# A change to a kernel

A Trainium2 kernel in raw Bass. Each change is traced through the code before it is run; then its result is given, and at the end why.

## The inputs

From the reference program:

~~~python
kernel_name = 'mk_seq_preln_d1_jaxref_r8_dae108'
_drawn_inputs = setup_inputs
def setup_inputs(seed: int=0):
    np.random.seed(seed)
    _w = jnp.asarray
    def _L0_attn_setup():
        import jax, jax.numpy as jnp
        import numpy as np
        HIDDEN = 512
        HEADS = 32
        D_K = HIDDEN // HEADS
        key = jax.random.key(seed)
        ks = jax.random.split(key, 5)
        scale = 1.0 / np.sqrt(HIDDEN)
        x = jax.random.normal(ks[0], (2, 256, HIDDEN), dtype=jnp.float32)
        w_q = jax.random.uniform(ks[1], (HIDDEN, HIDDEN), jnp.float32, -scale, scale)
        w_k = jax.random.uniform(ks[2], (HIDDEN, HIDDEN), jnp.float32, -scale, scale)
        w_v = jax.random.uniform(ks[3], (HIDDEN, HIDDEN), jnp.float32, -scale, scale)
        w_o = jax.random.uniform(ks[4], (HIDDEN, HIDDEN), jnp.float32, -scale, scale)
        return {'x': x, 'w_q': w_q, 'w_k': w_k, 'w_v': w_v, 'w_o': w_o}
    _L0_attn_in = _L0_attn_setup()
    def _L0_ffn_setup():
        import jax, jax.numpy as jnp
        import numpy as np
        H, F, E, K = (512, 800, 8, 2)
        B, S = (1, 64)
        key = jax.random.key(seed)
        k0, k1, k2, k3, k4 = jax.random.split(key, 5)
        x = jax.random.normal(k0, (B, S, H), dtype=jnp.float32)
        gate_w = jax.random.normal(k1, (E, H), dtype=jnp.float32) * 0.02
        w1 = jax.random.normal(k2, (E, F, H), dtype=jnp.float32) * 0.02
        w3 = jax.random.normal(k3, (E, F, H), dtype=jnp.float32) * 0.02
        w2 = jax.random.normal(k4, (E, H, F), dtype=jnp.float32) * 0.02
        return {'x': x, 'gate_w': gate_w, 'w1': w1, 'w2': w2, 'w3': w3}
    _L0_ffn_in = _L0_ffn_setup()
    _d = {'L0_attn_x': _L0_attn_in['x'], 'L0_attn_w_q': _L0_attn_in['w_q'], 'L0_attn_w_k': _L0_attn_in['w_k'], 'L0_attn_w_v': _L0_attn_in['w_v'], 'L0_attn_w_o': _L0_attn_in['w_o'], 'L0_ffn_gate_w': _L0_ffn_in['gate_w'], 'L0_ffn_w1': _L0_ffn_in['w1'], 'L0_ffn_w2': _L0_ffn_in['w2'], 'L0_ffn_w3': _L0_ffn_in['w3']}
    _x0 = _d['L0_attn_x']
    _d['L0_attn_x'] = jax.random.normal(jax.random.fold_in(jax.random.key(seed), 1), (2, 512, 512), dtype=_x0.dtype)
    del _x0
    return _d
def setup_inputs(seed=0):
    import zlib
    import numpy as np
    out = dict(_drawn_inputs(seed))
    spreads = {}
    factors = {'L0_attn_w_q': 5.831,
     'L0_attn_w_k': 4.907,
     'L0_attn_w_v': 3.023,
     'L0_attn_w_o': 3.0,
     'L0_ffn_gate_w': 3.956,
     'L0_ffn_w1': 3.502,
     'L0_ffn_w2': 3.421,
     'L0_ffn_w3': 3.413}
    for name, (base, spread) in spreads.items():
        noise = np.random.default_rng([zlib.crc32(name.encode()), seed]).standard_normal(out[name].shape)
        drawn = base * np.exp(spread * noise) if base else spread * noise
        out[name] = jnp.asarray(drawn.astype(out[name].dtype))
    for name, factor in factors.items():
        out[name] = (out[name] * factor).astype(out[name].dtype)
    return out
~~~

## The kernel

This version passes the check below. Parts that the changes do not touch are left out, as marked.

~~~python
import concourse.bass as bass
from concourse import mybir
from contextlib import ExitStack
P = 128
B, S, HID = 2, 512, 512
NH, D = 32, 16
T = B * S
NT = T // P
TPB = S // P
HC = HID // P
E, F, TOPK = 8, 800, 2
FC = -(-F // P)
# ... lines 13 to 32 left out
FILL = {57: (0, 0, 2), 58: (0, 2, 3), 59: (0, 3, 4), 60: (1, 0, 1), 61: (1, 1, 2), 62: (1, 2, 3), 63: (1, 3, 4)}
MORE_AT = SUBS * LAST + 2
NSUB = MORE_AT + 2 * EXTRA
UNIT = 2 * HC * P
TUNIT = 2 * HC * FTAIL
NU = FC
LOADS = ((0, 2), (2, 4), (4, NU))
W13 = (FC - 1) * UNIT + TUNIT
PARTS = 3
EPS = 1e-5
def moe_layer(nc: bass.Bass, x, wq, wk, wv, wo, gw, w13, w2, w2t, out):
    f32, f32r, bf16 = mybir.dt.float32, mybir.dt.float32r, mybir.dt.bfloat16
    fp16 = mybir.dt.float16
    i32, u32 = mybir.dt.int32, mybir.dt.uint32
    ALU, ACT, AX = mybir.AluOpType, mybir.ActivationFunctionType, mybir.AxisListType
    xn2_dram = nc.dram_tensor("xn2_rows", [1 + T, HID], f32, kind="Internal").ap()
    ctx = ExitStack()
    with ctx:
        def sem(name):
            return ctx.enter_context(nc.semaphore(name))
        def sb(c, name, shape, dt=f32):
            return c.enter_context(nc.sbuf_tensor(name, shape, dt))
        ident = sb(ctx, "ident", [P, P])
        idle_b = sb(ctx, "idle_b", [P, 2 * P], bf16)
        ones_b = sb(ctx, "ones_b", [P, P], bf16)
        before_b = sb(ctx, "before_b", [P, P], bf16)
        stats = sb(ctx, "stats", [P, NT, 6])
        aggr = sb(ctx, "aggr", [P, NT, 2])
        rstd = sb(ctx, "rstd", [P, NT])
        neg_max = sb(ctx, "neg_max", [P, 2, 4 * GH])
        max_rows = sb(ctx, "max_rows", [4 * GH, 2, P], f32r)
        e_of = sb(ctx, "e_of", [P, NT, E])
        e_before = sb(ctx, "e_before", [P, E, E])
        tile_of = sb(ctx, "tile_of", [P, E, E])
        sub_of = sb(ctx, "sub_of", [P, NSUB])
        full_at = sb(ctx, "full_at", [P, E, SUBS])
# ... lines 69 to 74 stand in the diff
        dump_1 = sb(ctx, "dump_1", [P, NSUB])
        gw_pad = sb(ctx, "gw_pad", [P, HC, 32])
        chunk_sum = sb(ctx, "chunk_sum", [P, E])
        proj = ExitStack()
        q_hi = sb(proj, "q_hi", [P, NT, S], f32r)
        q_lo = sb(proj, "q_lo", [P, NT, S], f32r)
        k_hi = sb(proj, "k_hi", [P, NT, S], f32r)
        k_lo = sb(proj, "k_lo", [P, NT, S], f32r)
        o_all = q_hi[:, :, :].bitcast(f32)
        wo_sb = q_lo[:, 0:HC, :].bitcast(f32)
        w_raw = [t[:, HC:2 * HC, :].bitcast(f32) for t in (q_lo, k_lo, k_hi)]
        att = ExitStack()
        q_shape, k_shape = [P, 4, S], [P, 4, S]
        q0 = sb(att, "q_stack0", q_shape, f32r)
        k0 = sb(att, "k_stack0", k_shape, f32r)
        v_ones = sb(att, "v_ones", [P, NT, NH, D, 2])
        sum_rec = sb(att, "sum_rec", [P, 2, GH * S // P])
        rec_row = sb(att, "rec_row", [P, S])
        pro = ExitStack()
        w_hi, w_lo = zip(*((sb(pro, f"w{n}_hi", [P, HC, HID], f32r), sb(pro, f"w{n}_lo", [P, HC, HID], f32r))
                           for n in "qkv"))
        pro.close()
        q1 = sb(att, "q_stack1", q_shape, f32r)
        k1 = sb(att, "k_stack1", k_shape, f32r)
        q2 = sb(att, "q_stack2", q_shape, f32r)
        k2 = sb(att, "k_stack2", k_shape, f32r)
        q3 = sb(att, "q_stack3", q_shape, f32r)
        k3 = sb(att, "k_stack3", k_shape, f32r)
        qs, ks = (q0, q1, q2, q3), (k0, k1, k2, k3)
        pro = ExitStack()
        x_sb = sb(pro, "x_sb", [P, NT, HID])
        xnT_hi = sb(pro, "xnT_hi", [P, HC, S], f32r)
        xnT_lo = sb(pro, "xnT_lo", [P, HC, S], f32r)
        pro.close()
        probs_t = sb(att, "probs_t", [P, 2, GH, S])
        o_raw = sb(att, "o_raw", [P, 2, S])
# ... lines 111 to 163 left out
        first = sb(ctx, "first", [P, E])
# ... lines 165 to 172 left out
        sub_0 = sb(ctx, "sub_0", [P, NT])
        row_0 = sb(ctx, "row_0", [P, NT])
        row_hot_0 = sb(ctx, "row_hot_0", [P, NT, P], bf16)
        token_of_0 = sb(ctx, "token_of_0", [P, NT, 2], fp16)
# ... lines 177 to 200 left out
        ps_m = ctx.enter_context(nc.psum_tensor("ps_m", [P, 512], f32))
# ... lines 202 to 215 left out
        s_const = sem("s_const")
        s_dve = sem("s_dve")
# ... lines 218 to 224 left out
        s_ones = sem("s_ones")
        s_sn = sem("s_sn")
        s_mx = sem("s_mx")
        s_mt = sem("s_mt")
        s_mr = sem("s_mr")
        s_st = sem("s_st")
        s_ex = sem("s_ex")
        s_pv = sem("s_pv")
        s_or = sem("s_or")
        s_so = [sem(f"s_so{r}") for r in range(2)]
        s_rc = sem("s_rc")
        s_rb = sem("s_rb")
        s_sh = sem("s_sh")
        s_on = sem("s_on")
        s_oc = [sem(f"s_oc{r}") for r in range(2)]
        s_zero, s_zt = sem("s_zero"), sem("s_zt")
        s_tail = sem("s_tail")
        s_init = sem("s_init")
        s_rows = sem("s_rows")
        s_rank_0, s_hot_0, s_inv_0 = (sem(n) for n in ("s_rank_0", "s_hot_0", "s_inv_0"))
        s_sorted, s_xt_0, s_xh_0, s_xl_0 = (sem(n) for n in ("s_sorted", "s_xt_0", "s_xh_0", "s_xl_0"))
        s_hot, s_inv, s_where = sem("s_hot"), sem("s_inv"), sem("s_where")
        s_heavy, s_invw, s_weight = sem("s_heavy"), sem("s_invw"), sem("s_weight")
        s_op, s_res, s_xn2, s_t2, s_t2e, s_lg = (sem(n) for n in ("s_op", "s_res", "s_xn2", "s_t2", "s_t2e", "s_lg"))
        s_lsh, s_lex, s_pick, s_rank, s_slot = (sem(n) for n in ("s_lsh", "s_lex", "s_pick", "s_rank", "s_slot"))
        s_w13 = [sem(f"s_w13_{q}") for q in range(len(LOADS))]
        s_w2 = sem("s_w2")
        s_hi13, s_lo13 = sem("s_hi13"), sem("s_lo13")
        s_hi2 = sem("s_hi2")
        s_lo2 = [sem(f"s_lo2_{h}") for h in range(3)]
        s_xg = [sem(f"s_xg{m}") for m in range(SUBS)]
        s_xt, s_xh, s_xl = (sem(n) for n in ("s_xt", "s_xh", "s_xl"))
        s_ug, s_up, s_silu, s_act = (sem(n) for n in ("s_ug", "s_up", "s_silu", "s_act"))
        s_ah, s_al = (sem(n) for n in ("s_ah", "s_al"))
        s_tail_lo, s_tail_sum = sem("s_tail_lo"), sem("s_tail_sum")
        s_down, s_yt, s_yr, s_ye = (sem(n) for n in ("s_down", "s_yt", "s_yr", "s_ye"))
# ... lines 261 to 267 stand in the diff
                jobs += [("t", b, i) for i in range(TPB)]
            jobs += [(kind, b, i) for kind in "qk" for i in range(HC)]
            if b == 0:
                jobs += [("v", 0, 0), ("v", 0, 1), ("t", 1, 0), ("v", 0, 2), ("t", 1, 1), ("v", 0, 3),
                         ("t", 1, 2), ("t", 1, 3)]
            else:
                jobs += [("v", b, i) for i in range(TPB)]
        n_of = {j: n for n, j in enumerate(jobs)}
        a_count = [n + 1 for n in range(len(jobs))]
        d_count, c = [], 0
        for j in jobs:
            c += j[0] in "tqk"
            d_count.append(c)
        nj = len(jobs) // B
        bank_of = [n % NB for n in range(nj)] + [(0, 1, 2, 3, 6)[n % 5] for n in range(nj)]
        job_bank = [banks[k] for k in bank_of]
        early = [divmod(n, 4 * TPB) for n in range(8 * TPB)]
        between = [[early.pop(0) for _ in range(0 if n < TPB - 1 else 2 + n % 2) if early] for n in range(nj)]
        def job_read(eng, n):
            if jobs[n][0] in "tqk":
                eng.wait_ge(s_jd, d_count[n])
            eng.wait_ge(s_ja, a_count[n])
        def head_at(g, j, rows):
            at, slot, row = (g // 2) % RING, 2 * (g % 2) + j // 2, HALF * (j % 2)
            return [t[at][row:row + rows, slot, :] for t in (qs, ks)]
        def scores_at(u2):
            pair, par = divmod(u2, 2)
            slot, qt = divmod(pair, TPB)
            return 2 * slot + par, qt, par * 2 * TPB + slot * TPB + qt
        turns = []
        for s in range(-2, NG):
            lead = 2 if s < 0 else 7
            turns += [(s + 2, u2) for u2 in range(lead)]
            turns += [(s + 1, "maxima")] * (s + 1 >= 0)
            turns += [(s + 2, u2) for u2 in range(lead, 4 * TPB)]
        turns = [t for t in turns if t[0] < NG]
# ... lines 304 to 364 left out
        def _(sp):
# ... lines 366 to 455 left out
            def load2(e, cond):
                sp.dma_start(w2_sb[:, 0:FC - 1, :].rearrange("p c f -> p (c f)"),
                             w2[bass.ds(e, 1), :, :].rearrange("a p n -> (a p) n"), cond=cond).then_inc(s_w2, 16)
                sp.dma_start(w2_sb[0:STACK, FC - 1, :],
                             w2t[bass.ds(e, 1), :, :].broadcast_to([3, FTAIL, HID]), cond=cond).then_inc(s_w2, 16)
# ... lines 461 to 473 left out
                load13(q, 0, None)
            for b in range(B):
                sp.wait_ge(s_xn2, TPB * (b + 1))
                sp.dma_start(xn2_dram[1:1 + T, :].rearrange("(n p) h -> p n h", p=P)[:, b * TPB:(b + 1) * TPB, :],
                             xn2[:, b * TPB:(b + 1) * TPB, :]).then_inc(s_rows, 16)
            for m in range(subs_of(0)):
                sp.wait_ge(s_xg[m], 16)
            sp.wait_ge(s_tail, 1)
            load2(0, None)
            sp.wait_ge(s_slot, 1)
            for i in range(1, E):
                ahead(i)
            n = tiles_taken(sp)
            with sp.Fori(E, MT) as i:
                with sp.If(i < n):
                    ahead(i)
        @block.gpsimd
        def _(pool):
            pool.memset(idle_b[:, :], 1.0).then_inc(s_idle, 1)
            pool.memset(ident[:, :], 0.0).then_inc(s_zero, 1)
            pool.memset(before_b[:, :], 1.0).then_inc(s_zero, 1)
            pool.memset(rec_row[:, :], 0.0).then_inc(s_zero, 1)
            pool.wait_ge(s_zero, 3)
            pool.affine_select(out=ident[:, :], in_=ident[:, :], compare_op=ALU.not_equal, fill=1.0,
                               base=0, pattern=[[-1, P]], channel_multiplier=1).then_inc(s_const, 1)
            pool.affine_select(out=before_b[:, :], in_=before_b[:, :], compare_op=ALU.is_gt, fill=0.0,
                               base=0, pattern=[[1, P]], channel_multiplier=-1).then_inc(s_const, 1)
            pool.memset(ones_b[:, :], 1.0).then_inc(s_const, 1)
            pool.wait_ge(s_xn, TPB)
            pool.memset(v_ones[:, :, :, :, 1], 1.0).then_inc(s_const, 1)
            def prepare(r):
                pool.memset(ks[r][:, :, :].bitcast(f32), 1.0).then_inc(s_ones, 1)
            prepare(0)
            pool.iota(e_of[:, :, :], pattern=[[0, NT], [1, E]], base=0, channel_multiplier=0,
                      allow_small_or_imprecise_dtypes=True).then_inc(s_const, 1)
# ... lines 509 to 514 stand in the diff
            pool.iota(full_at[:, :, :], pattern=[[0, E], [CAP_MORE, SUBS]], base=0, channel_multiplier=0,
                      allow_small_or_imprecise_dtypes=True).then_inc(s_const, 1)
            pool.iota(key_bias[:, 1:E], pattern=[[-1, E - 1]], base=E - 1, channel_multiplier=0,
                      allow_small_or_imprecise_dtypes=True).then_inc(s_const, 1)
            pool.memset(key_bias[:, 0:1], float(2 * E * T)).then_inc(s_const, 1)
            pool.memset(cap_bias[:, 1:E], float(CAP + STEP)).then_inc(s_const, 1)
            pool.memset(cap_bias[:, 0:1], float(CAP_0)).then_inc(s_const, 1)
            pool.iota(token_parts[:, 0, :, :], pattern=[[0, TOPK], [P, NT]], base=0, channel_multiplier=0,
                      allow_small_or_imprecise_dtypes=True).then_inc(s_const, 1)
            pool.iota(token_parts[:, 1, :, :], pattern=[[0, TOPK], [0, NT]], base=1, channel_multiplier=1,
                      allow_small_or_imprecise_dtypes=True).then_inc(s_const, 1)
            pool.iota(dump_1[:, 0:SUBS * LAST].rearrange("p (t m) -> p t m", m=SUBS), pattern=[[0, LAST], [P, SUBS]],
                      base=T + 1, channel_multiplier=1, allow_small_or_imprecise_dtypes=True).then_inc(s_const, 1)
            pool.iota(dump_1[:, SUBS * LAST:NSUB].rearrange("p (t m) -> p t m", m=2), pattern=[[0, EXTRA + 1], [P, 2]],
                      base=T + 1, channel_multiplier=1, allow_small_or_imprecise_dtypes=True).then_inc(s_const, 1)
            pool.memset(gw_pad[:, :, :], 0.0).then_inc(s_gz, 1)
            pool.memset(e_before[:, :, :], 1.0).then_inc(s_zt, 1)
            pool.wait_ge(s_zt, 1)
            pool.affine_select(out=e_before[:, :, :], in_=e_before[:, :, :], compare_op=ALU.is_gt, fill=0.0,
                               base=0, pattern=[[1, E], [-1, E]], channel_multiplier=0).then_inc(s_const, 1)
            pool.wait_ge(s_job, n_of["q", 1, HC - 1] + 1)
            prepare(1)
            pool.wait_ge(s_job, n_of["k", 1, HC - 1] + 1)
            prepare(2)
            pool.wait_ge(s_job, len(jobs))
            prepare(3)
            for g in range(NG - 1):
                pool.wait_ge(s_sh, g + 1)
                if g >= 2:
                    pool.wait_ge(s_oc[g % 2], 16 * (g // 2))
                pool.tensor_tensor(o_norm[:, g % 2, :], o_raw[:, g % 2, :], rec_all[:, :],
                                   ALU.mult).then_inc(s_on, 1)
                if g == 10:
                    pool.wait_ge(s_wo, 16)
                    for c in range(HC):
                        pool.tensor_copy(wo_hi[:, c, :], wo_sb[:, c, :]).then_inc(s_woh, 1)
                    for c in range(HC):
                        pool.wait_ge(s_woh, c + 1)
                        pool.tensor_tensor(wo_lo[:, c, :], wo_sb[:, c, :], wo_hi[:, c, :].bitcast(f32),
                                           ALU.subtract).then_inc(s_wol, 1)
                if g % 2 == 1:
# ... lines 556 to 560 left out
                    pool.tensor_tensor(o_lo[:, c, :], o_all[:, c, :], o_hi[:, c, :].bitcast(f32),
                                       ALU.subtract).then_inc(s_ol, 1)
# ... lines 563 to 570 left out
            def rows_in(i, count):
# ... lines 572 to 574 left out
                pool.tensor_tensor(carrier[:, SUBS:], dump_1[:, 0:1], dump_1[:, 0:1], ALU.add)
                gather(from_now, i)
            def add_rows(i, count):
# ... lines 578 to 580 left out
                for m in range(n):
                    rows = rows_of_sub(i, m)
                    pool.wait_ge(s_ye, subs_ahead(i) + m + 1)
                    pool.tensor_tensor(carrier[:, m:m + 1], dump_1[:, 0:1], dump_1[:, 0:1], ALU.add)
                    pool.indirect_dma_start(
                        out=out[:, :], out_offset=bass.IndirectOffsetOnAxis(ap=to_now[0:rows, m:m + 1], axis=0),
                        in_=y_sb[0:rows, m, :], in_offset=None, compute_op=ALU.add).then_inc(s_add[m], 16)
# ... lines 588 to 595 left out
            pool.tensor_tensor(carrier[:, SUBS:], dump_1[:, 0:1], dump_1[:, 0:1], ALU.add).then_inc(s_sent, 1)
# ... lines 597 to 616 left out
        def _(pe):
# ... lines 618 to 677 left out
            for n, (kind, b, i) in enumerate(jobs):
                if n == 0:
                    pe.wait_ge(s_idle, 1)
                    keep_warm(job_bank[NB - 1], 40)
                    pe.wait_ge(s_const, 1)
# ... lines 683 to 692 left out
                else:
                    which = "qkv".index(kind)
                    at = slice(i * P, (i + 1) * P)
                    opening = kind == "q" and (b, i) in ((0, 0), (0, 1), (1, 0))
                    if opening:
# ... lines 698 to 701 left out
                    for c in range(0 if opening else HC):
# ... lines 703 to 718 left out
            pe.wait_ge(s_const, N_CONST)
# ... lines 720 to 794 left out
                                     start=(c == 0), stop=(c == HC - 1))
                return last
            projection(2, 0, HC)
            projection(3, 0, HC)
            pe.wait_ge(s_ex, UNITS * NG)
            project(ps4[:, 0, :], TPB, 0, HC - 1)
            project(ps4[:, 1, :], TPB + 1, 0, HC - 1)
            for t in range(3):
                turned(t)
            project(ps4[:, 2, :], TPB + 2, 0, HC - 1)
            for n in range(3):
                project(ps4[:, n, :], TPB + n, HC - 1, HC)
            project(ps4[:, 3, :], TPB + 3, 0, HC)
            turned(3)
            turned(4)
            pe.wait_ge(s_or, NG)
            keep_warm(ps_o, 4)
            turned(5)
            chunk_logits(0, 0, TPB)
            keep_warm(ps_o, 4)
            turned(6)
            summed(0, 0, TPB)
            chunk_logits(1, TPB, NT - 1)
            turned(7)
            summed(1, TPB, NT - 1)
            logits(NT - 1).then_inc(s_lg, 1)
            keep_warm(ps4[:, 0, :], 10)
            pe.wait_ge(s_pick, 1)
            pk = picks[:, :, :].rearrange("p t e -> p (t e)")
            for d in range(1, NT):
                pe.matmul(ps_m[:, d * E:NT * E], ones_b[:, :], pk[:, 0:(NT - d) * E],
                          start=(d == 1), stop=False, skip_group_check=True)
            pe.matmul(ps_m[:, 0:NT * E], before_b[:, :], pk, start=False, stop=True,
                      skip_group_check=True).then_inc(s_rank_0, 1)
            for t in range(NT):
                last = pe.matmul(ps2[:, 0, 0:E], ones_b[:, :], pk[:, t * E:(t + 1) * E],
# ... lines 831 to 838 stand in the diff
            keep_warm(ps4[:, 1, :], 40)
            def slots():
                for k in range(TOPK):
                    pe.wait_ge(s_hot, k + 1)
                    for t in range(NT):
                        last = pe.matmul(ps2[:, 0, 0:NSUB], row_hot[:, k, t, :], token_of[:, k, t, :],
                                         start=(k == 0 and t == 0), stop=(k == TOPK - 1 and t == NT - 1))
                last.then_inc(s_inv, 1)
            def slot_weights():
                for k in range(TOPK):
                    pe.wait_ge(s_heavy, k + 1)
                    for t in range(NT):
                        last = pe.matmul(ps_m[:, 0:PARTS * NSUB], row_hot[:, k, t, :],
                                         weight_of[:, k, t, :, :].rearrange("p a m -> p (a m)"),
                                         start=(k == 0 and t == 0), stop=(k == TOPK - 1 and t == NT - 1))
                last.then_inc(s_invw, 1)
            def rows_in(i, m):
                rows = rows_of_sub(i, m)
                pe.wait_ge(s_xg[m], 16 * (landed(i, m) + 1))
                if not isinstance(i, int):
                    pe.wait_ge(s_ye, subs_ahead(i))
                if not (isinstance(i, int) and i == 0):
                    pe.wait_ge(s_xl, subs_ahead(i) + max(m - 1, 0))
                for c in range(HC):
                    last = pe.transpose(rows_bank(i, m)[:, c * P:c * P + rows], xg[0:rows, m, c * P:(c + 1) * P],
                                        ident[0:rows, 0:rows])
                last.then_inc(s_xt, 1)
            def up(i):
                cap = cap_of(i)
                first = isinstance(i, int) and i == 0
                second = isinstance(i, int) and i == 1
                if first:
                    pe.wait_ge(s_xl, 1)
                    pe.wait_ge(s_xl_0, 1)
# ... lines 873 to 879 stand in the diff
                    if u == 1 and isinstance(i, int) and not first and not by_rows(i - 1):
                        rows_out(i - 1)
                    pe.wait_ge(s_lo13, NU * i + u + 1)
                    if u == 0 and not first:
                        pe.wait_ge(s_act, NU * i)
                    at, size = unit_at(u)
                    wide = size // (2 * HC)
                    pair = 2 * (u % 2)
                    if u < NU - 1:
                        for half, done in ((0, s_ug), (1, s_up)):
                            if u >= 2:
                                pe.wait_ge((s_silu, s_act)[half], NU * i + u - 1)
                            for c in range(HC):
                                if first and u == half == 0 and c == HC // 2:
                                    pe.wait_ge(s_xl, subs_of(0))
                                w = slice(at + (half * HC + c) * wide, at + (half * HC + c + 1) * wide)
                                last = three(ps4[:, pair + half, 0:cap], w13_hi[:, w], w13_lo[:, w], xgT_hi[:, c, 0:cap],
                                             xgT_lo[:, c, 0:cap], c == 0, c == HC - 1)
                            last.then_inc(done, 1)
                    else:
                        pe.wait_ge(s_silu, NU * i + u - 1)
                        for c in range(HC):
                            pe.matmul(ps4[:, pair, 0:cap], tail_w[:, c, :, :].rearrange("p a n -> p (a n)"),
                                      xgT_hi[:, c, 0:cap], start=(c == 0), stop=(c == HC - 1), skip_group_check=True)
                        for c in range(HC):
                            last = pe.matmul(ps4[0:2 * wide, pair, 0:cap], tail_w[:, c, 0, :], xgT_lo[:, c, 0:cap],
                                             start=False, stop=(c == HC - 1), skip_group_check=True)
                        last.then_inc(s_up, 1)
            def rows_out(i):
                pe.wait_ge(s_yt, HC * (thirds(i) + 1))
                for m in range(subs_of(i)):
                    rows = rows_of_sub(i, m)
                    for h in range(HC):
                        last = pe.transpose(y_bank(i, m)[0:rows, h * P:(h + 1) * P], yT[:, h, m * P:m * P + rows],
                                            ident[:, :])
                    last.then_inc(s_yr, 1)
            def down(i, h):
                first = isinstance(i, int) and i == 0
                if h >= 2:
                    pe.wait_ge(s_yt, HC * thirds(i) + h - 1)
                elif not first:
# ... lines 921 to 991 left out
        def _(a):
# ... lines 993 to 1056 left out
            def split13(i, u):
                first = isinstance(i, int) and i == 0
                a.wait_ge(s_w13[min(u // 2, len(LOADS) - 1)], 16 * (i + 1))
                if not first:
# ... lines 1061 to 1092 left out
            def silu(i, u, cap):
                first = isinstance(i, int) and i == 0
# ... lines 1095 to 1101 left out
                elif not first:
# ... lines 1103 to 1196 left out
        def _(v):
            chain, norms = [0], [0]
            def link(ins):
                chain[0] += 1
                ins.then_inc(s_dve, 1)
                v.wait_ge(s_dve, chain[0])
# ... lines 1203 to 1206 left out
            def variance(t0, t1):
# ... lines 1208 to 1210 left out
                v.tensor_scalar(rstd[:, t0:t1], aggr[:, t0:t1, 1], EPS, None, ALU.add).then_inc(s_var, 1)
            def scaled(to, x, t0, t1, done):
# ... lines 1213 to 1215 left out
                for t in range(t0, t1):
                    v.tensor_scalar(to[:, t, :], x[:, t, :], aggr[:, t, 0:1], rstd[:, t:t + 1],
                                    ALU.subtract, ALU.mult).then_inc(done, 1)
            def weights(which):
                v.wait_ge(s_wh, which + 1)
                at = slice(P if which == 0 else 0, HID)
                v.tensor_tensor(w_lo[which][:, :, at], w_raw[which][:, :, at], w_hi[which][:, :, at].bitcast(f32),
                                ALU.subtract).then_inc(s_wl, 1)
# ... lines 1224 to 1236 left out
            v.tensor_tensor(w_lo[0][:, :, 0:P], w_raw[0][:, :, 0:P], w_hi[0][:, :, 0:P].bitcast(f32),
                            ALU.subtract).then_inc(s_wql, 1)
            scaled(x_sb, x_sb, 2, TPB, s_xn)
            for n, (kind, b, i) in enumerate(jobs):
# ... lines 1241 to 1248 left out
                if kind == "t":
                    v.wait_ge(s_ja, a_count[n])
                    at = slice(i * P, (i + 1) * P)
                    v.tensor_tensor(xnT_lo[:, :, at], job_bank[n].rearrange("p (c t) -> p c t", c=HC),
                                    xnT_hi[:, :, at].bitcast(f32), ALU.subtract).then_inc(s_jd, 1)
                elif kind in "qk":
                    hi, lo = (q_hi, q_lo) if kind == "q" else (k_hi, k_lo)
                    v.wait_ge(s_ja, a_count[n])
                    v.tensor_tensor(lo[:, b * HC + i, :], job_bank[n], hi[:, b * HC + i, :].bitcast(f32),
                                    ALU.subtract).then_inc(s_jd, 1)
# ... lines 1259 to 1261 left out
            def residual(t):
# ... lines 1263 to 1265 left out
                v.tensor_tensor(x1[:, t, :], o, x1[:, t, :], ALU.add).then_inc(s_res, 1)
# ... lines 1267 to 1298 left out
            v.tensor_tensor(o_norm[:, (NG - 1) % 2, :], o_raw[:, (NG - 1) % 2, :], rec_all[:, :],
                            ALU.mult).then_inc(s_on, 1)
# ... lines 1301 to 1305 left out
            v.tensor_tensor(o_lo[:, NG // 2 - 1, :], o_all[:, NG // 2 - 1, :], o_hi[:, NG // 2 - 1, :].bitcast(f32),
                            ALU.subtract).then_inc(s_endl, 1)
# ... lines 1308 to 1311 left out
                    scaled(xn2, x1, t - 1, t, s_xn2)
                spread_x1(t, t + 1)
            scaled(xn2, x1, NT - 1, NT, s_xn2)
            v.wait_ge(s_const, N_CONST)
            wide = lambda a: a.unsqueeze(2).broadcast_to([P, NT, E])
            def split13(i, u):
                v.wait_ge(s_hi13, NU * i + u + 1)
                if not (isinstance(i, int) and i == 0):
                    v.wait_ge(s_up, NU * (i - 1) + u + 1)
                at = slice(unit_at(u)[0], sum(unit_at(u)))
                if u < NU - 1:
                    v.tensor_tensor(w13_lo[:, at], w13_sb[:, at], w13_hi[:, at].bitcast(f32),
                                    ALU.subtract).then_inc(s_lo13, 1)
                else:
                    v.tensor_tensor(tail_w[:, :, 1, :], w13_sb[:, at].rearrange("p (c n) -> p c n", c=HC),
                                    tail_w[:, :, 0, :].bitcast(f32), ALU.subtract).then_inc(s_lo13, 1)
            for n, tiles in enumerate((range(TPB), range(TPB, NT - 1), range(NT - 1, NT))):
                if n == 1:
                    split13(0, 0)
                v.wait_ge(s_lg, n + 1)
                lg = lg_banks[n][:, 0:NT * E].rearrange("p (t e) -> p t e", e=E)
                for t in tiles:
                    ins = v.max(top[:, t, :], lg[:, t, :])
                link(ins)
                for t in tiles:
                    ins = v.max_index(top_i[:, t, :], top[:, t, :], lg[:, t, :])
            link(ins)
            link(v.tensor_copy(top_f[:, :, :], top_i[:, :, :]))
            for k in range(TOPK):
                ins = v.tensor_tensor(pick[:, k, :, :], e_of[:, :, :], wide(top_f[:, :, k]), ALU.is_equal)
            link(ins)
            v.tensor_tensor(picks[:, :, :], pick[:, 0, :, :], pick[:, 1, :, :], ALU.add).then_inc(s_pick, 1)
            v.tensor_tensor(gap[:, :], top[:, :, 1], top[:, :, 0], ALU.subtract).then_inc(s_lsh, 1)
            link(v.tensor_tensor(tokens[:, :, :], token_parts[:, 0, :, :], token_parts[:, 1, :, :], ALU.add))
            v.tensor_tensor(tokens_0[:, :], tokens[:, 0, :], picks[:, :, 0], ALU.mult)
            rank_0 = ps_m[:, 0:NT * E].rearrange("p (t e) -> p t e", e=E)[:, :, 0]
# ... lines 1348 to 1357 stand in the diff
            link(v.scalar_tensor_tensor(key[:, :], count_e, float(E), key_bias[:, :], ALU.mult, ALU.add))
            link(v.tensor_tensor(above[:, :, :], key[:, :].unsqueeze(1).broadcast_to([P, E, E]),
                                 key[:, :].unsqueeze(2).broadcast_to([P, E, E]), ALU.is_gt))
            v.wait_ge(s_inv_0, 1)
            v.tensor_copy(from_row_0[:, :], ps4[:, 0, 0:2]).then_inc(s_where, 1)
            link(v.tensor_reduce(place[:, :], above[:, :, :], AX.X, ALU.add))
            link(v.scalar_tensor_tensor(cap_e[:, :], place[:, :], -float(STEP), cap_bias[:, :], ALU.mult, ALU.add))
            link(v.tensor_tensor(over[:, :], count_e, cap_e[:, :], ALU.subtract))
            v.tensor_tensor(beyond[:, 0, :, :], ps_m[:, 0:NT * E].rearrange("p (t e) -> p t e", e=E),
                            per_expert(cap_e[:, :]), ALU.subtract).then_inc(s_sorted, 1)
            link(v.tensor_tensor(full[:, :, :], over[:, :].unsqueeze(2).broadcast_to([P, E, SUBS]), full_at[:, :, :],
                                 ALU.is_gt))
            link(v.tensor_reduce(c_f[:, :], full[:, :, :], AX.X, ALU.add))
            link(v.tensor_tensor(c_bef[:, :, :], e_before[:, :, :],
                                 c_f[:, :].unsqueeze(1).broadcast_to([P, E, E]), ALU.mult))
            link(v.tensor_reduce(first[:, :], c_bef[:, :, :], AX.X, ALU.add))
            link(v.tensor_tensor(ends[:, :], first[:, :], c_f[:, :], ALU.add))
            v.tensor_scalar(over_at[:, :], first[:, :], float(CAP_MORE), float(P * MORE_AT), ALU.mult, ALU.add)
            link(v.scalar_tensor_tensor(base_e[:, :], place[:, :], float(SUBS * P), cap_e[:, :], ALU.mult, ALU.add))
            v.tensor_tensor(slot_e[:, :, :], beyond[:, 0, :, :], per_expert(base_e[:, :]), ALU.add)
            link(v.tensor_tensor(jump[:, :], over_at[:, :], base_e[:, :], ALU.subtract))
            link(v.scalar_tensor_tensor(beyond[:, 1, :, :], beyond[:, 0, :, :], 0.0, per_expert(jump[:, :]),
                                        ALU.is_ge, ALU.mult))
            link(v.tensor_tensor(slot_e[:, :, :], slot_e[:, :, :], beyond[:, 1, :, :], ALU.add))
            for k in range(TOPK):
                ins = v.tensor_tensor(slot_p[:, k, :, :], pick[:, k, :, :], slot_e[:, :, :], ALU.mult)
            link(ins)
            link(v.tensor_reduce(slot_f[:, :, :], slot_p[:, :, :, :], AX.X, ALU.add))
            link(v.tensor_copy(scaled_i[:, :, :], slot_f[:, :, :]))
            link(v.tensor_scalar(sub_i[:, :, :], scaled_i[:, :, :], 7, None, ALU.arith_shift_right))
            link(v.tensor_copy(slot_sub[:, :, :], sub_i[:, :, :]))
            v.scalar_tensor_tensor(slot_row[:, :, :], slot_sub[:, :, :], -float(P), slot_f[:, :, :], ALU.mult, ALU.add)
            def experts_of_tiles():
                wide_p = place[:, :].unsqueeze(1).broadcast_to([P, E, E])
                v.tensor_tensor(passed[:, :, :], ends[:, :].unsqueeze(1).broadcast_to([P, E, E]), tile_of[:, :, :], ALU.is_le)
                link(v.tensor_tensor(owner[:, 0, :, :], wide_p, tile_of[:, :, :], ALU.is_equal))
                v.tensor_reduce(tile_f[:, E:MT], passed[:, 0:EXTRA, :], AX.X, ALU.add)
                link(v.tensor_tensor(owner[:, 1, :, :], owner[:, 0, :, :], e_of[:, :, :], ALU.mult))
                link(v.tensor_reduce(tile_f[:, 0:E], owner[:, 1, :, :], AX.X, ALU.add))
# ... lines 1397 to 1399 left out
                link(v.tensor_tensor(new_f[:, 1:MT], tile_f[:, 1:MT], tile_f[:, 0:MT - 1], ALU.subtract))
                v.tensor_scalar(new_i[:, :], new_f[:, :], 0.0, None, ALU.not_equal).then_inc(s_slot, 1)
            def subs_hot():
                subs = sub_of[:, :].unsqueeze(1).broadcast_to([P, NT, NSUB])
                for k in range(TOPK):
                    ins = v.tensor_tensor(sub_hot[:, k, :, :], subs,
                                          slot_sub[:, k, :].unsqueeze(2).broadcast_to([P, NT, NSUB]), ALU.is_equal)
                link(ins)
            def tokens_of(k):
                v.tensor_tensor(token_of[:, k, :, :], sub_hot[:, k, :, :],
                                tokens[:, k, :].unsqueeze(2).broadcast_to([P, NT, NSUB]), ALU.mult)
            def rows_of(k):
                v.tensor_tensor(row_hot[:, k, :, :], row_of[:, :].unsqueeze(1).broadcast_to([P, NT, P]),
                                slot_row[:, k, :].unsqueeze(2).broadcast_to([P, NT, P]), ALU.is_equal).then_inc(s_hot, 1)
            def tables():
                v.wait_ge(s_inv, 1)
                v.tensor_copy(from_row[:, :], ps2[:, 0, 0:NSUB]).then_inc(s_where, 1)
                link(v.tensor_copy(inv[:, 0, :], ps2[:, 0, 0:NSUB]))
                link(v.scalar_tensor_tensor(empty[:, :], inv[:, 0, :], 0.0, dump_1[:, :], ALU.is_equal, ALU.mult))
                v.scalar_tensor_tensor(to_row[:, :], inv[:, 0, :], -1.0, empty[:, :],
                                       ALU.add, ALU.add).then_inc(s_where, 1)
            def token_weights():
                v.wait_ge(s_lex, 1)
                link(v.tensor_scalar(wrec[:, :], second[:, :], 1.0, None, ALU.add))
                link(v.reciprocal(wtok[:, 0, :], wrec[:, :]))
                link(v.tensor_tensor(wtok[:, 1, :], wtok[:, 0, :], second[:, :], ALU.mult))
                link(v.tensor_copy(parts[:, 0, :, :], wtok[:, :, :]))
                link(v.tensor_tensor(w_rest[:, 0, :, :], wtok[:, :, :], parts[:, 0, :, :], ALU.subtract))
                link(v.tensor_copy(parts[:, 1, :, :], w_rest[:, 0, :, :]))
                link(v.tensor_tensor(w_rest[:, 1, :, :], w_rest[:, 0, :, :], parts[:, 1, :, :], ALU.subtract))
                link(v.tensor_copy(parts[:, 2, :, :], w_rest[:, 1, :, :]))
            def weights_of(k):
                for n in range(PARTS):
                    ins = v.tensor_tensor(weight_of[:, k, :, n, :], sub_hot[:, k, :, :],
                                          parts[:, n, k, :].unsqueeze(2).broadcast_to([P, NT, NSUB]), ALU.mult)
                ins.then_inc(s_heavy, 1)
            def weights_in():
                v.wait_ge(s_invw, 1)
                link(v.tensor_copy(weight_parts[:, :, :].rearrange("p a m -> p (a m)"), ps_m[:, 0:PARTS * NSUB]))
                link(v.tensor_tensor(inv[:, 1, :], weight_parts[:, 0, :], weight_parts[:, 1, :], ALU.add))
                v.tensor_tensor(inv[:, 1, :], inv[:, 1, :], weight_parts[:, 2, :], ALU.add).then_inc(s_weight, 1)
            def split2(i, h):
# ... lines 1442 to 1444 left out
                v.tensor_tensor(w2_lo[:, c, :], w2_sb[:, c, :], w2_hi[:, c, :].bitcast(f32),
                                ALU.subtract).then_inc(s_lo2[h], 1)
                if h:
                    at = slice(FTAIL, 2 * FTAIL)
                    v.tensor_tensor(w2_hi[at, FC - 1, :], w2_sb[at, FC - 1, :], w2_hi[at, FC - 1, :].bitcast(f32),
                                    ALU.subtract).then_inc(s_lo2[2], 1)
            def rows_lo(i, m):
# ... lines 1452 to 1456 left out
                v.tensor_tensor(xgT_lo[:, :, at], rows_bank(i, m).rearrange("p (c t) -> p c t", c=HC)[:, :, 0:rows],
                                xgT_hi[:, :, at].bitcast(f32), ALU.subtract).then_inc(s_xl, 1)
            def gated(i, u, cap):
                if u == NU - 1:
                    v.wait_ge(s_tail_lo, i + 1)
                    v.tensor_tensor(tail_sum[:, 0:cap], ps4[0:2 * FTAIL, 2 * (u % 2), 0:cap], tail_lo[:, 0:cap],
                                    ALU.add).then_inc(s_tail_sum, 1)
                v.wait_ge(s_silu, NU * i + u + 1)
                v.wait_ge(s_up, NU * i + u + 1)
                if u >= 2:
                    v.wait_ge(s_al, NU * i + u - 1)
                elif not (isinstance(i, int) and i == 0):
                    v.wait_ge(s_al, NU * i)
                pair = 2 * (u % 2)
                if u < NU - 1:
                    v.tensor_tensor(act[:, u % 2, 0:cap], gate[:, u % 2, 0:cap], ps4[:, pair + 1, 0:cap],
                                    ALU.mult).then_inc(s_act, 1)
                else:
                    at = slice(FTAIL, 2 * FTAIL)
                    v.tensor_tensor(act[at, u % 2, 0:cap], gate[at, u % 2, 0:cap], tail_sum[at, 0:cap],
                                    ALU.mult).then_inc(s_act, 1)
            def inner_lo(i, u, cap):
                v.wait_ge(s_ah, NU * i + u + 1)
                downs_done(v, i)
                if u < NU - 1:
                    v.tensor_tensor(act_lo[:, u, 0:cap], act[:, u % 2, 0:cap], act_hi[:, u, 0:cap].bitcast(f32),
                                    ALU.subtract).then_inc(s_al, 1)
                else:
                    at = slice(FTAIL, 2 * FTAIL)
                    v.tensor_tensor(act_hi[2 * FTAIL:STACK, u, 0:cap], act[at, u % 2, 0:cap], act_hi[at, u, 0:cap].bitcast(f32),
                                    ALU.subtract).then_inc(s_al, 1)
            def step(i):
                opening, second = (isinstance(i, int) and i == n for n in range(2))
                cap = cap_of(i)
                for u in range(NU):
                    gated(i, u, cap)
                    if 1 <= u < NU - 1:
                        inner_lo(i, u - 1, cap)
                    if opening and u <= NU - 3:
                        split13(0, u + 2)
# ... lines 1497 to 1505 stand in the diff
                    if second and u == 1:
                        weights_of(1)
                    if second and u == 2:
                        weights_in()
                    if u in (3, 4):
                        split2(i, u - 3)
                    if u == NU - 2:
                        inner_lo(i, u, cap)
                inner_lo(i, NU - 1, cap)
                if isinstance(i, int) and i < LAST:
                    for m in range(SUBS):
                        if m < subs_of(i + 1):
                            rows_lo(i + 1, m)
                        for u in ((0, 1), (2, 3), (4, 5, 6))[m]:
                            split13(i + 1, u)
            v.wait_ge(s_sent, 1)
            subs_hot()
            rows_lo(0, 0)
            for half, (ready, done) in enumerate(((s_xh_0, s_xl_0), (s_xh, s_xl))):
                v.wait_ge(ready, half + 1)
                at = xgT_lo[:, 2 * half:2 * half + 2, P:2 * P]
                v.tensor_tensor(at, ps2[:, half, 0:2 * P].rearrange("p (c t) -> p c t", c=2),
                                xgT_hi[:, 2 * half:2 * half + 2, P:2 * P].bitcast(f32), ALU.subtract).then_inc(done, 1)
            split13(0, 1)
            tokens_of(0)
            tokens_of(1)
            rows_of(0)
            for i in range(E):
                step(i)
            n = tiles_taken(v)
            with v.Fori(E, MT) as i:
                with v.If(i < n):
                    for m in range(2):
                        rows_lo(i, m)
                    for u in range(NU):
                        split13(i, u)
# ... lines 1542 to 1578 left out
~~~

## The check

Each version is built for the chip and then run in the instruction-level simulator with its race detector on. The run must end, and the outputs must be finite and agree with the reference within bounds. A version can fail by a data race, a semaphore race, a deadlock, NaN or inf, wrong values, a read of memory that it has not written, or a refusal by the build. The simulator fills memory that was never written with NaN and refuses most reads of bytes that still belong to an earlier tile.

## Change 1, to the kernel above

~~~diff
--- before.py
+++ after.py
@@ -69,6 +69,7 @@
         key_bias = sb(ctx, "key_bias", [P, E])
         cap_bias = sb(ctx, "cap_bias", [P, E])
         row_of = sb(ctx, "row_of", [P, P])
+        row_of_b = sb(ctx, "row_of_b", [P, P], bf16)
         tokens_0 = sb(ctx, "tokens_0", [P, NT])
         from_row_0 = sb(ctx, "from_row_0", [P, 2], u32)
         token_parts = sb(ctx, "token_parts", [P, 2, TOPK, NT])
@@ -261,7 +262,7 @@
         s_last = sem("s_last")
         s_add = [sem(f"s_add{m}") for m in range(SUBS)]
         s_now, s_sent = sem("s_now"), sem("s_sent")
-        N_CONST = 18
+        N_CONST = 19
         jobs = []
         for b in range(B):
             if b == 0:
@@ -509,6 +510,8 @@
             pool.iota(tile_of[:, :, :], pattern=[[1, E], [0, E]], base=0, channel_multiplier=0,
                       allow_small_or_imprecise_dtypes=True).then_inc(s_const, 1)
             pool.iota(row_of[:, :], pattern=[[1, P]], base=0, channel_multiplier=0,
+                      allow_small_or_imprecise_dtypes=True).then_inc(s_const, 1)
+            pool.iota(row_of_b[:, :], pattern=[[1, P]], base=0, channel_multiplier=0,
                       allow_small_or_imprecise_dtypes=True).then_inc(s_const, 1)
             pool.iota(sub_of[:, :], pattern=[[1, NSUB]], base=0, channel_multiplier=0,
                       allow_small_or_imprecise_dtypes=True).then_inc(s_const, 1)
@@ -831,8 +834,8 @@
                                  start=(t == 0), stop=(t == NT - 1))
             last.then_inc(s_rank, 1)
             keep_warm(ps4[:, 1, :], 8)
-            pe.wait_ge(s_hot_0, 1)
             for t in range(NT):
+                pe.wait_ge(s_hot_0, t + 1)
                 last = pe.matmul(ps4[:, 0, 0:2], row_hot_0[:, t, :], token_of_0[:, t, :],
                                  start=(t == 0), stop=(t == NT - 1))
             last.then_inc(s_inv_0, 1)
@@ -873,7 +876,7 @@
                 else:
                     pe.wait_ge(s_xl, subs_ahead(i) + subs_of(i))
                 for u in range(NU):
-                    if u == 3 and first:
+                    if u == 2 and first:
                         slots()
                     if u == 3 and second:
                         slot_weights()
@@ -1348,10 +1351,11 @@
             v.wait_ge(s_rank_0, 1)
             link(v.tensor_scalar(sub_0[:, :], rank_0, float(P), None, ALU.is_ge))
             v.tensor_tensor(token_of_0[:, :, 1], tokens_0[:, :], sub_0[:, :], ALU.mult)
-            link(v.scalar_tensor_tensor(row_0[:, :], sub_0[:, :], -float(P), rank_0, ALU.mult, ALU.add))
-            v.tensor_tensor(token_of_0[:, :, 0], tokens_0[:, :], token_of_0[:, :, 1], ALU.subtract)
-            v.tensor_tensor(row_hot_0[:, :, :], row_of[:, :].unsqueeze(1).broadcast_to([P, NT, P]),
-                            row_0[:, :].unsqueeze(2).broadcast_to([P, NT, P]), ALU.is_equal).then_inc(s_hot_0, 1)
+            v.scalar_tensor_tensor(row_0[:, :], sub_0[:, :], -float(P), rank_0, ALU.mult, ALU.add)
+            link(v.tensor_tensor(token_of_0[:, :, 0], tokens_0[:, :], token_of_0[:, :, 1], ALU.subtract))
+            for t in range(NT):
+                v.tensor_scalar(row_hot_0[:, t, :], row_of_b[:, :], row_0[:, t:t + 1], None,
+                                ALU.is_equal).then_inc(s_hot_0, 1)
             v.wait_ge(s_rank, 1)
             count_e = ps2[:, 0, 0:E]
             per_expert = lambda a: a.unsqueeze(1).broadcast_to([P, NT, E])
@@ -1497,9 +1501,8 @@
                     if opening and u == 0:
                         rows_of(1)
                     if opening and u == 1:
+                        tables()
                         experts_of_tiles()
-                    if opening and u == 2:
-                        tables()
                     if second and u == 0:
                         token_weights()
                         weights_of(0)
~~~

### Trace

1. The hunks, in order.
- Hunk 1 adds SBUF tensor `row_of_b` [128,128] bf16, 256 bytes a partition.
- Hunk 2 raises `N_CONST` from 18 to 19 (`s_const`).
- Hunk 3 adds a GpSimd `iota` into `row_of_b` with one more `s_const` increment.
- Hunk 4 moves the PE wait on `s_hot_0` into the `t` loop as `t + 1`; touches `row_hot_0`, `token_of_0`, `ps4[:, 0, 0:2]`.
- Hunk 5 moves `slots()` from u=3 to u=2 of `up(0)`; touches `s_hot`, `s_inv`, `ps2[:, 0, 0:NSUB]`.
- Hunk 6 moves a `link` from the `row_0` write to the `token_of_0[:, :, 0]` write and splits the `row_hot_0` write into 8 `tensor_scalar` ops, each incrementing `s_hot_0`.
- Hunk 7 moves `tables()` from u=2 to u=1 of `step(0)`, ahead of `experts_of_tiles()`; touches `s_inv`, `s_where`, `from_row`, `inv`, `empty`, `to_row`.

2. Count of `s_const`. Old increments: ident, before_b, ones_b, v_ones, e_of (5), tile_of, row_of, sub_of (8), full_at, key_bias twice, cap_bias twice (13), token_parts twice, dump_1 twice (17), e_before (18). That matches 18; the new iota makes 19. `v.wait_ge(s_const, N_CONST)` stands before the first read of `row_of_b` and needs the full total, so the iota has completed. The early `pe.wait_ge(s_const, 1)` concerns the first increments, which come before the new one in the Pool code.

3. Values and operands. The iota gives 0..127 along the free axis, exact in bf16. `row_0 = rank_0 - 128*sub_0` is fp32, read as a [128,1] pointer scalar. The Trainium skill, "DVE: scalar operands, raw-bit mode, write accounting and state across instructions", states that such a scalar is converted to fp32 at its own dtype, so `is_equal` compares the same numbers as before. All operands are SBUF from partition 0. The iota call carries `allow_small_or_imprecise_dtypes=True`; whether a bf16 iota target needs anything more, the Trainium skill does not say.

4. Hunk 6, order on the vector queue after the change:
 a. `link(... sub_0 ...)`, waited.
 b. `v.tensor_tensor(token_of_0[:, :, 1], tokens_0, sub_0, mult)`, no increment.
 c. `v.scalar_tensor_tensor(row_0, ...)`, now no increment and no wait.
 d. `link(v.tensor_tensor(token_of_0[:, :, 0], tokens_0, token_of_0[:, :, 1], subtract))`.
 e. eight `tensor_scalar` ops reading `row_0[:, t:t+1]`.
Is `row_0` ordered before e? The link on d increments `s_dve` at d's completion and waits for it, and c precedes d on the same strict-FIFO queue. The pair c to e has a wait between it, on a later instruction.

5. Is `token_of_0[:, :, 1]` ordered before its read? b writes it (elements 1, 3, ..., 15 of each partition) and d reads exactly those elements. Before the change the sequence was b, `link(c)`, d: the wait `v.wait_ge(s_dve, chain[0])` on c's completion stood between b and d. After the change the sequence is b, c, d with no `wait_ge` anywhere between b and d; d's own link waits after d, not before it. The last wait ahead of d is a's, which precedes b. So no semaphore orders this read after its write. The Trainium skill, "VectorE: DVE Perf Modes", warns that the per-op drain does not make a same-engine read-after-write safe and that the compiler treats it as needing a semaphore. It also reports that one intervening DVE op removed the stale read in measurement, and c is such an op, so the silicon might return right values; that is a timing observation, not an ordering edge. Every other printed same-engine read-after-write in this vector program has a link or a wait in between, for example `tokens_0` before b through a's link. The finding: an unordered write and read of `token_of_0[:, :, 1]`, present on every run.

6. Hunk 4. Trip t=0 waits `s_hot_0 >= 1`, t=4 waits 5, t=7 waits 8; the vector loop gives exactly 8 increments from one queue in order. The matmul also reads `token_of_0[:, t, :]`, both halves written before d's link, which precedes every increment. The final value is now 8 instead of 1; any other wait on `s_hot_0` would lie in lines left out. The group keeps `start=(t == 0)` and `stop=(t == NT - 1)`.

7. Hunks 5 and 7, deadlock question. PE at u=2 of `up(0)` waits `s_hot >= 1`, then `>= 2`. `rows_of(0)` runs before `step(0)`; `rows_of(1)` runs at u=0 after `gated(0, 0)`, which needs `s_silu >= 1` and `s_up >= 1`, given by PE at u=0. PE at u=1 needs `s_lo13 >= 2`, from `split13(0, 1)` before the loop. So PE reaches `slots()` and passes it. The vector at u=1 runs `gated(0, 1)` (`s_up >= 2`, PE u=1), `inner_lo(0, 0)`, `split13(0, 3)`, then `tables()` waits `s_inv >= 1`. `slots()` needs nothing from the vector later than u=0, so `s_inv` arrives. PE then waits `s_lo13 >= 3` (`split13(0, 2)` at vector u=0), `s_silu >= 1`, `s_act >= 1`, all earlier. `s_hi13 >= 4` comes from scalar lines left out. No cycle shows in the printed lines.

8. `slots()` overwrites `ps2[:, 0, 0:NSUB]`. Earlier readers of that bank: `count_e` reads and the `xgT_lo` half-0 subtract, all on the vector before `rows_of(0)` increments `s_hot`; PE also waited `s_xl_0 >= 1`, and that op followed `s_xh_0`, the scalar's read. `token_of` is written by `tokens_of(0/1)` ahead of the first `s_hot` increment. The bank is free by u=2.

9. `tables()` before `experts_of_tiles()`: the two touch different tensors in the printed lines (writes to `inv`, `empty`, `to_row`, `from_row` against `passed`, `owner`, `tile_f`, `new_f`, `new_i`); lines 1397 to 1399 are left out. `s_where` still runs 1, 2, 3 from one queue. `link` counts at build time, so `chain` stays consistent with one link moved.

10. Weighing. The counts, the new constant and the moved `slots()`/`tables()` pair close. The one fault is step 5: d reads `token_of_0[:, :, 1]` with no wait after b's write, since the link that covered it moved onto d itself. It stands on every schedule and comes before the moved blocks execute. A pass would need the detector to accept in-order issue with one op between. The forecast is a data race on `token_of_0`.

Verdict before the run: it fails with a data race (chance of passing: 17 in 100).

### Result

The version failed with a data race.

~~~text
RaceCondition: Single-core race (core 0)
READ(token_of_0) without proper synchronization with prior op WRITE(token_of_0) which is DVE instruction #421, but this READ is only synchronized with DVE instructions through #420.
Prior Instruction I-8365 : DVE TensorTensor wait:S[s_dve]>=38 out=[dt.float16@token_of_0_set+1:[[16, 128], [2, 8]]] in=[dt.float32@tokens_0_set:[[8, 128], [1, 8]], dt.float32@sub_0_set:[[8, 128], [1, 8]]] op=AluOpType.mult 
Current Instruction I-8367 : DVE TensorTensor out=[dt.float16@token_of_0_set:[[16, 128], [2, 8]]] in=[dt.float32@tokens_0_set:[[8, 128], [1, 8]], dt.float16@token_of_0_set+1:[[16, 128], [2, 8]]] op=AluOpType.subtract  update:S[s_dve]++1
~~~

## Trying a fix

Step 5 found this fault. DVE instruction #421 is its write b, I-8365, and I-8367 is its read d, synchronized only through #420, the `sub_0` link (`s_dve>=38`). The repair must put a wait or an explicit drain between them; restoring `link` to the `row_0` write does so and also orders step 4's scalar reads.

~~~diff
--- before.py
+++ after.py
@@ -1352,6 +1352,6 @@
             link(v.tensor_scalar(sub_0[:, :], rank_0, float(P), None, ALU.is_ge))
             v.tensor_tensor(token_of_0[:, :, 1], tokens_0[:, :], sub_0[:, :], ALU.mult)
-            v.scalar_tensor_tensor(row_0[:, :], sub_0[:, :], -float(P), rank_0, ALU.mult, ALU.add)
-            link(v.tensor_tensor(token_of_0[:, :, 0], tokens_0[:, :], token_of_0[:, :, 1], ALU.subtract))
+            link(v.scalar_tensor_tensor(row_0[:, :], sub_0[:, :], -float(P), rank_0, ALU.mult, ALU.add))
+            v.tensor_tensor(token_of_0[:, :, 0], tokens_0[:, :], token_of_0[:, :, 1], ALU.subtract)
             for t in range(NT):
                 v.tensor_scalar(row_hot_0[:, t, :], row_of_b[:, :], row_0[:, t:t + 1], None,
~~~

The wait after the `row_0` write now stands ahead of both the subtract and the eight comparisons, and the number of links stays the same. The tensor engine reads `token_of_0` behind an `s_hot_0` increment of a later vector instruction, as in the passing kernel. The remaining risk is a second fault that this one hid: the bf16 iota, or the earlier `slots()` and `tables()` against left-out uses of `ps2`. The printed orders favour a pass. Chance of passing: 82 in 100.

The patched version passed the check.

The run confirms that restoring the earlier `link` cures the fault; the patched version was not run on a chip. The number of links is the same as in the kernel before the change, and the moved one stands on the `row_0` write again. What is given up is one part of the change, the move of the `link` onto the subtract. The bf16 `iota`, the split comparison loop and the earlier `slots()` and `tables()` passed together, and no run tested any of them alone.

## Why change 1 failed

The rule comes from the message: a Vector read of what an earlier Vector instruction wrote needs a wait that covers the writer or a later vector instruction, or an explicit drain, and queue order alone does not count. A helper that waits after its own instruction cannot order what that instruction reads after an earlier write. Before the change, `link(v.scalar_tensor_tensor(row_0[:, :], ...))` stood between the write and the read.

Harm on a chip is unsettled. The Trainium skill, "VectorE: DVE Perf Modes", says a same-engine read-after-write without a semaphore can read stale data, yet reports that one intervening DVE op removed it. The `row_0` op intervenes here and the checker still objects.

The trace in hindsight. Step 5 decided it and holds. One clause of step 7 is loose: the printed PE lines at u=0 increment `s_ug` and `s_up`, not `s_silu`, whose increment lies in lines left out. The `s_const` recount in step 2 holds: 18, then 19.

Step 3 left the bf16 `iota` open. Steps 6, 7 and 9 rested partly on left-out lines: other waits on `s_hot_0`, the scalar's `s_hi13 >= 4`, and part of `experts_of_tiles()`. The patched version keeps all those edits, so they build and pass in the simulator. Step 10's doubt is settled for the checker: one op between write and read is not accepted as order. No second fault showed.

To carry over. When a helper that increments and then waits after its instruction is moved to another vector instruction, list, among the pairs that the old wait stood between, at least every write-then-read pair, unlinked earlier writes included. Check that before each reader there is still a wait that covers the write or a later instruction of the same queue. The wait that such a helper adds to the reader itself comes after the read.
